# A change to a kernel

A Trainium2 kernel in raw Bass. Each change is traced through the code before it is run; then its result is given, and at the end why.

## The inputs

From the reference program:

~~~python
kernel_name = 'mk_prb_d1_jaxref_r8_c1e1c4'
~~~

The reference program's inputs, by name, type and shape:

~~~text
L0_attn_x: float32 [4, 512, 128]
L0_attn_Wq: float32 [128, 128]
L0_attn_Wk: float32 [128, 128]
L0_attn_Wv: float32 [128, 128]
L0_attn_Wo: float32 [128, 128]
L0_attn_W_down_kv: float32 [128, 32]
L0_attn_W_up_k: float32 [32, 128]
L0_attn_W_up_v: float32 [32, 128]
L0_ffn_Wr: float32 [8, 128]
L0_ffn_br: float32 [8]
L0_ffn_W1: float32 [8, 512, 128]
L0_ffn_b1: float32 [8, 512]
L0_ffn_W2: float32 [8, 128, 512]
L0_ffn_b2: float32 [8, 128]
L0_ffn_ln_w: float32 [128]
L0_ffn_ln_b: float32 [128]
~~~

## The kernel

This version passes the check below. Parts that the changes do not touch are left out, as marked.

~~~python
import concourse.bass as bass
from concourse import mybir
from contextlib import ExitStack
fp32 = mybir.dt.float32
bf16 = mybir.dt.bfloat16
i32 = mybir.dt.int32
ALU = mybir.AluOpType
ACT = mybir.ActivationFunctionType
AX = mybir.AxisListType
P = 128
B, S, D = 4, 512, 128
HEADS, HD = 16, 8
LATENT = 32
EXPERTS, F = 8, 512
QT = S // P
TILES = B * QT
PAIRS = B * HEADS
FC = F // P
CLAMP = 10000.0
SCALE = 1.0 / (float(D) ** 0.5 + 1e-8)
SLOTS = 2
SAFE = 64.0
GROUP = 4
GROUPS = PAIRS // GROUP
UNITS = 2 * PAIRS
# ... lines 26 to 31 stand in the diff
TOP = 2
WORK = 40
assert WORK >= (TOP * TILES * P + EXPERTS * (P - 1)) // P and WORK % 4 == 0
PANEL = 2 * F + D + FC
VW = HD + 1
def build(nc, x, wq, wk, wv, wo, w_down, w_up_k, w_up_v, w_router, b_router, w1, b1, w2, b2, ln_w, ln_b,
          decay, identity, fold, mend, head_ones, below, counting, out):
    with ExitStack() as ctx:
        def sb(name, shape, dt=fp32):
            return ctx.enter_context(nc.sbuf_tensor(name, shape, dt))
        def sem(name):
            return ctx.enter_context(nc.semaphore(name))
# ... lines 44 to 47 left out
        wq_sb, wk_sb, wv_sb, wq_cols = (early[:, n, :] for n in range(4))
        y_rows = early[:].rearrange("p (a c) d -> p a c d", a=2)
        wo_sb = sb("wo_sb", [D, D])
        wdown_sb = sb("wdown_sb", [D, LATENT])
        wup_sb = sb("wup_sb", [LATENT, 2, D])
        wkvT_sb = sb("wkvT_sb", [D, D])
        wlatT_sb = sb("wlatT_sb", [LATENT, D])
        wrec_sb = sb("wrec_sb", [D, 2, D])
        wr_sb = sb("wr_sb", [EXPERTS, D])
        wrT_sb = sb("wrT_sb", [D, EXPERTS])
        rows_sb = sb("rows_sb", [1, EXPERTS + 2 * D])
        rows_bc = sb("rows_bc", [P, EXPERTS + 2 * D])
        ones_row = sb("ones_row", [1, P])
        b1_sb = sb("b1_sb", [EXPERTS * FC, P])
        w_raw = sb("w_raw", [P, 2, EXPERTS * FC, P])
# ... lines 63 to 65 left out
        w1T, w2T, b2_wide, b1T = (panels[:, :, a:z] for a, z in ((0, F), (F, 2 * F), (2 * F, 2 * F + D), (2 * F + D, PANEL)))
# ... lines 67 to 70 left out
        ident = sb("ident", [P, P])
        stats = sb("stats", [P, TILES, 6])
        mv = sb("mv", [P, TILES, 2])
        std = sb("std", [P, TILES])
        rstd = sb("rstd", [P, TILES])
        shift = sb("shift", [P, TILES])
        newton = sb("newton", [P, 3, TILES])
        logits = sb("logits", [P, TILES, EXPERTS])
        rank = sb("rank", [P, TILES, EXPERTS])
        chosen = sb("chosen", [P, TOP, TILES, EXPERTS])
        first, second = chosen[:, 0], chosen[:, 1]
        pick = sb("pick", [P, TILES, EXPERTS])
        top = sb("top", [P, 8, TILES])
        below_sb = sb("below_sb", [P, P])
        all_ones = sb("all_ones", [P, P])
        counting_sb = sb("counting_sb", [P, WORK])
        ends = sb("ends", [P, 3, EXPERTS])
        out_heads = sb("out_heads", [P, S])
        running = out_heads[:, 0:2 * P].rearrange("p (a t e) -> p a t e", a=2, t=TILES)
        placed = out_heads[:, 2 * P:4 * P].rearrange("p (a t e) -> p a t e", a=TOP, t=TILES)
# ... lines 91 to 98 left out
        v_sb = sb("v_sb", [P, TILES, HEADS, VW])
# ... lines 100 to 110 left out
        k_norm_max = sb("k_norm_max", [HEADS, B])
        bound = sb("bound", [HEADS, B])
        bound_max = sb("bound_max", [HEADS, 1])
        verdict = sb("verdict", [1, 4])
        flag = sb("flag", [1, 1], i32)
        folded = sb("folded", [P, S])
        parts = sb("parts", [P, 2, PARTS, S], bf16)
        inv_fast = sb("inv_fast", [P, QT, GROUP, 1])
        stacked = sb("stacked", [P, 2, 2, HEADS, S], bf16)
# ... lines 120 to 122 left out
        def over(n, size, part=P):
            a = words[0:part, spot[0]:spot[0] + n * size].rearrange("p (n s) -> p n s", n=n)
# ... lines 125 to 127 left out
        q_head, k_head = over(SLOTS, S, HD), over(SLOTS, S, HD)
# ... lines 129 to 131 left out
        hidden = loose[:, 2 * P:2 * P + 2 * F].rearrange("p (a c s) -> p a c s", a=2, c=FC)
# ... lines 133 to 138 left out
        attnT = kT_sb[:].rearrange("p (t f) -> p t f", t=TILES)
        ps = ctx.enter_context(nc.psum_tensor("ps", [P, 8, 512], fp32))
        q_scr = nc.dram_tensor("q_scr", (PAIRS, HD, S), fp32, kind="Internal").ap()
        k_scr = nc.dram_tensor("k_scr", (PAIRS, HD, S), fp32, kind="Internal").ap()
# ... lines 143 to 149 stand in the diff
        ones_set, var_ready, std_ready, rstd_ready, xn_ready, xn_scaled = (
            sem(n) for n in ("ones_set", "var_ready", "std_ready", "rstd_ready", "xn_ready", "xn_scaled"))
        prep_psum, prep_copied, rows_copied = sem("prep_psum"), sem("prep_copied"), sem("rows_copied")
        xnT_psum, xnT_ready = sem("xnT_psum"), sem("xnT_ready")
        w1T_psum, w1T_ready, w2T_psum, w2T_ready = (sem(n) for n in ("w1T_psum", "w1T_ready", "w2T_psum", "w2T_ready"))
        qk_psum, v_psum, logits_psum, qk_ready, v_ready, logits_ready, ones_cast = (
            sem(n) for n in ("qk_psum", "v_psum", "logits_psum", "qk_ready", "v_ready", "logits_ready", "ones_cast"))
        gap_ready, gap_exp = sem("gap_ready"), sem("gap_exp")
        scores_ready, scores_read, max_ready, probs_ready = (
            sem(n) for n in ("scores_ready", "scores_read", "max_ready", "probs_ready"))
        probsT_psum, probsT_ready, attn_psum, attn_read = (
            sem(n) for n in ("probsT_psum", "probsT_ready", "attn_psum", "attn_read"))
        zeros_set, scr_zero, sel_ready, prefix_psum, slots_ready, owner_ready, scattered = (
            sem(n) for n in ("zeros_set", "scr_zero", "sel_ready", "prefix_psum", "slots_ready", "owner_ready", "scattered"))
        x_tile_in = [sem(f"x_tile_in{u}") for u in range(2)]
        y_out = [sem(f"y_out{u}") for u in range(2)]
        y_back = [sem(f"y_back{b}") for b in range(B)]
        xT_psum, xT_read, panel_ready, hT_psum, hidden_ready, y_psum, y_read = (
            sem(n) for n in ("xT_psum", "xT_read", "panel_ready", "hT_psum", "hidden_ready", "y_psum", "y_read"))
        combine_step, acc_ready = sem("combine_step"), sem("acc_ready")
        x_back = sem("x_back")
# ... lines 171 to 177 stand in the diff
            sem(n) for n in ("fast_scores", "fast_fixed", "fast_probs", "fast_used", "fast_out", "fast_heads",
                             "fast_outT", "fast_done"))
        fast_step, after_step = sem("fast_step"), sem("after_step")
        attnT_psum, attnT_ready, wo_psum, z_var, z_std, out_ready = (
            sem(n) for n in ("attnT_psum", "attnT_ready", "wo_psum", "z_var", "z_std", "out_ready"))
        def head_rows(ap, b):
            return ap[:, b * S:(b + 1) * S]
        def split(eng, waiter, then, b, sides):
            waiter.wait_ge(const_in, 48)
            for side in sides:
                kept = (qT_sb, kT_sb)[side]
                buf = folded[:]
                waiter.wait_ge(qk_ready, 2 * b + side + 1)
# ... lines 191 to 201 stand in the diff
        LOOP_FROM, LOOP_TO = 2, 9
        def expert_of(eng, i):
            return eng.value_load(owner[0:1, bass.ds(i, 1)] if not isinstance(i, int) else owner[0:1, i:i + 1],
                                  min_val=0, max_val=EXPERTS - 1)
        block = ctx.enter_context(nc.Block())
        @block.gpsimd
        def _(pool):
            steps = [0]
            def then(ins, signal=None):
                if signal is None:
                    steps[0] += 1
                    ins.then_inc(pool_step, 1)
# ... lines 214 to 227 stand in the diff
            for t in range(TILES):
                for c in range(TOP):
                    nc.gpsimd.indirect_dma_start(x_scr, bass.IndirectOffsetOnAxis(ap=slot_i[:, c, t:t + 1], axis=0),
                                                 xn[:, t, :], None).then_inc(scattered, 16)
            pool.wait_ge(flag_ready, 1)
            fast = pool.value_load(flag[0:1, 0:1], min_val=0, max_val=1)
            with pool.If(fast == 1):
                for b in range(2, B):
                    split(nc.gpsimd, pool, then, b, (0, 1))
            for u in range(2):
                pool.wait_ge(y_out[u], WORK // 4 * 16)
            pool.wait_ge(scattered, TOP * TILES * 16)
            for t in range(TILES):
                for c in range(TOP):
                    nc.gpsimd.indirect_dma_start(gathered[:, c, t, :], None, y_scr,
                                                 bass.IndirectOffsetOnAxis(ap=slot_i[:, c, t:t + 1], axis=0)).then_inc(y_back[t // QT], 16)
            for b in range(B):
                pool.wait_ge(y_back[b], TOP * QT * 16)
                tiles = slice(b * QT, (b + 1) * QT)
                for c in range(TOP):
                    nc.gpsimd.tensor_tensor(gathered[:, c, tiles, :], gathered[:, c, tiles, :],
                                            top[:, 6 + c, tiles].unsqueeze(2).to_broadcast([P, QT, D]), ALU.mult).then_inc(combine_step, 1)
                pool.wait_ge(combine_step, b * (TOP + 1) + TOP)
                nc.gpsimd.tensor_tensor(gathered[:, 0, tiles, :], gathered[:, 0, tiles, :], gathered[:, 1, tiles, :],
                                        ALU.add).then_inc(combine_step, 1)
                pool.wait_ge(combine_step, b * (TOP + 1) + TOP + 1)
                nc.gpsimd.tensor_tensor(acc[:, tiles, :], acc[:, tiles, :], gathered[:, 0, tiles, :], ALU.add).then_inc(acc_ready, 1)
        @block.sync
        def _(sp):
            for b in range(B):
                sp.dma_start(x_sb[:, b * QT:(b + 1) * QT, :],
# ... lines 259 to 265 stand in the diff
            for dst, src in ((ones_f[:], head_ones), (fold_sb[:], fold), (mend_sb[:], mend)):
                sp.dma_start(dst, src).then_inc(const_in, 16)
            sp.dma_start(w1_sb, w1.rearrange("e (c p) h -> p (e c) h", p=P)).then_inc(w1_in, 16)
            sp.dma_start(w2_sb.rearrange("p (e c) f -> p e (c f)", c=FC),
                         w2.rearrange("e h f -> h e f")).then_inc(w2_in, 16)
            for dst, src in ((wo_sb[:], wo), (below_sb[:], below), (counting_sb[:], counting),
                             (b2_wide, b2.unsqueeze(0).to_broadcast([P, EXPERTS, D]))):
                sp.dma_start(dst, src).then_inc(late_in, 16)
            sp.wait_ge(zeroed, 1)
# ... lines 275 to 281 stand in the diff
                                             parts[:, side, part, :]).then_inc(rows_in[b % 2], 16)
            stack_rows(0)
            sp.wait_ge(zeros_set, 1)
            sp.dma_start(x_scr.rearrange("(j p) d -> p j d", p=P), zeros[:].unsqueeze(1).to_broadcast([P, WORK, D])).then_inc(scr_zero, 16)
            stack_rows(1)
            sp.wait_ge(flag_ready, 1)
            fast = sp.value_load(flag[0:1, 0:1], min_val=0, max_val=1)
            for b in range(2):
                sp.wait_ge(rows_in[b], len(PRODUCTS) * 2 * 16)
            with sp.If(fast == 1):
                for b in range(2, B):
                    sp.wait_ge(fast_scores, 2 * (b - 1) * UNITS // B)
                    stack_rows(b)
            with sp.Else():
                sp.wait_ge(qk_ready, 2 * B)
                sp.dma_start(decay_sb, decay.rearrange("(t p) k -> p t k", p=P)).then_inc(decay_in, 16)
                for sc, src in ((q_scr, qT_sb), (k_scr, kT_sb)):
                    for b in range(B):
                        sp.dma_start(sc[b * HEADS:(b + 1) * HEADS].rearrange("h d s -> d h s"),
                                     head_rows(src, b)).then_inc(scratch_out, 16)
                sp.wait_ge(scratch_out, 2 * B * 16)
                def load_head(pair, u):
                    sp.dma_start(q_head[:, u:u + 1, :], q_scr[bass.ds(pair, 1)].rearrange("a d s -> d a s")).then_inc(head_in[u], 16)
                    sp.dma_start(k_head[:, u:u + 1, :], k_scr[bass.ds(pair, 1)].rearrange("a d s -> d a s")).then_inc(head_in[u], 16)
                for u in range(SLOTS):
                    load_head(u, u)
                with sp.Fori(0, PAIRS // SLOTS - 1) as m:
                    n = m * SLOTS
                    for u in range(SLOTS):
                        sp.wait_ge(scores_ready, (n + (u + 1)) * QT)
                        load_head(n + (SLOTS + u), u)
            sp.wait_ge(v_psum, B)
            sp.wait_ge(logits_psum, 1)
            for b in range(B):
                sp.dma_start(x_again[:, b * QT:(b + 1) * QT, :], x[b].rearrange("(t p) d -> p t d", p=P)).then_inc(x_back, 16)
            for t in range(TILES):
                sp.wait_ge(out_ready, t + 1)
                sp.dma_start(out[t // QT, (t % QT) * P:(t % QT + 1) * P, :], z[:, t, :]).then_inc(stored, 16)
# ... lines 320 to 337 stand in the diff
                for t in range(QT):
                    last = nc.tensor.transpose(ps[:, 4 + b, t * P:(t + 1) * P], xn[:, b * QT + t, :], ident[:])
                last.then_inc(xnT_psum, 1)
            def project(b):
                tok, base = slice(b * S, (b + 1) * S), b % 2 * 4
                if b < 2:
                    pe.wait_ge(prep_copied, 5)
                    pe.wait_ge(xnT_ready, 3 if b else 1)
                else:
                    pe.wait_ge(xnT_ready, b + 1)
                    pe.wait_ge(qk_ready, 2 * (b - 1))
                    pe.wait_ge(v_ready, b - 1)
                nc.tensor.matmul(ps[:, base, :], wq_cols, xnT[:, tok], start=True, stop=True)
                nc.tensor.matmul(ps[:, base + 1, :], wrec_sb[:, 0, :], xnT[:, tok], start=True, stop=True).then_inc(qk_psum, 1)
                for t in range(QT):
                    tile = xnT[:, (b * QT + t) * P:(b * QT + t + 1) * P]
                    last = nc.tensor.matmul(ps[:, base + 2, t * D:(t + 1) * D], tile, wrec_sb[:, 1, :], start=True, stop=True)
                last.then_inc(v_psum, 1)
            def norms(b):
# ... lines 357 to 359 left out
                if b:
                    pe.wait_ge(norms_read, b)
                for side in range(2):
                    last = nc.tensor.matmul(ps[32 * side:32 * side + HEADS, 7, :], ones_b[:], squares[:, side, :],
# ... lines 364 to 367 left out
            pe.wait_ge(rows_copied, 1)
            for t in range(TILES):
                last = nc.tensor.matmul(ps[:, 3, t * EXPERTS:(t + 1) * EXPERTS], xnT[:, t * P:(t + 1) * P], wrT_sb[:],
                                        start=True, stop=True)
            last.then_inc(logits_psum, 1)
            project(1)
            for b in range(2, B):
                norms(b - 2)
# ... lines 376 to 388 stand in the diff
            pe.wait_ge(logits_ready, 1)
            for e in range(2):
                turn_weights(e)
            pe.wait_ge(checks_ready, 1)
            nc.tensor.transpose(ps[0:1, 5, 0:P], all_finite[:], ident[:])
# ... lines 394 to 410 stand in the diff
                    group, half, g = n // (2 * GROUP), n // GROUP % 2, n % GROUP
                    b, h = divmod(group * GROUP + g, HEADS)
                    if n % (UNITS // B) == 0:
# ... lines 414 to 420 left out
                def outputs(quad, k):
# ... lines 422 to 428 left out
                    for g in range(GROUP):
                        b, h = divmod(group * GROUP + g, HEADS)
                        last = nc.tensor.matmul(ps[32 * g:32 * g + VW, OUT_BANK, :], v_sb[:, b * QT + tile, h, :],
                                                probs_fast[:, quad % 2, g, k * S:(k + 1) * S],
                                                start=first_tile, stop=last_tile)
                    if k == 1:
                        last.then_inc(fast_used, 1)
                def turn(group):
# ... lines 437 to 444 stand in the diff
                def attend(part):
                    units, quads, groups = (range(part * m // 2, (part + 1) * m // 2) for m in (UNITS, QUADS, GROUPS))
                    for n in range(units[0], units[-1] + 1 + 3 * GROUP):
# ... lines 448 to 458 left out
            with pe.Else():
# ... lines 460 to 463 left out
                def transposes(s):
                    for k in range(QT):
                        last = nc.tensor.transpose(ps[:, 2 + s, k * P:(k + 1) * P], probs[:, s, k * P:(k + 1) * P], ident[:])
                    last.then_inc(probsT_psum, 1)
                def pair_outputs(b, h, s):
                    for k in range(QT):
                        last = nc.tensor.matmul(ps[:, 4 + s, 0:HD], probsT[:, s, k * P:(k + 1) * P],
                                                v_sb[:, bass.ds(b * QT + k, 1), bass.ds(h, 1), 0:HD], start=(k == 0), stop=(k == QT - 1))
                    last.then_inc(attn_psum, 1)
                with pe.Fori(0, B) as b, pe.Fori(0, HEADS // SLOTS) as m:
                    n = b * HEADS + m * SLOTS
# ... lines 475 to 485 left out
            def step(q, u):
                i = 4 * q + u
                if live(i):
# ... lines 489 to 491 left out
                    nc.tensor.transpose(ps[:, 4 + u % 2, 0:P], x_rows[:, u // 2, u % 2, :], ident[:]).then_inc(xT_psum, 1)
# ... lines 493 to 504 left out
                if live(i):
# ... lines 506 to 508 left out
                    for c in range(FC):
                        last = nc.tensor.matmul(ps[:, 7, 0:D], hidden[:, u % 2, c, :],
                                                panel[:, (u - 2) % 4, F + c * D:F + (c + 1) * D],
                                                start=(c == 0), stop=(c == FC - 1))
# ... lines 513 to 523 left out
            for b in range(B):
                for t in range(QT):
                    last = nc.tensor.transpose(ps[:, b, t * P:(t + 1) * P],
                                               attn[:, b * QT + t, :, :].rearrange("p h d -> p (h d)"), ident[:])
                last.then_inc(attnT_psum, 1)
            for b in range(B):
                pe.wait_ge(attnT_ready, b + 1)
                for t in range(QT):
                    last = nc.tensor.matmul(ps[:, 4 + b, t * D:(t + 1) * D], attnT[:, b * QT + t, :], wo_sb[:],
                                            start=True, stop=True)
# ... lines 534 to 558 stand in the diff
                act.wait_ge(xnT_psum, b + 1)
                nc.scalar.copy(xnT[:, b * S:(b + 1) * S], ps[:, 4 + b, :]).then_inc(xnT_ready, 1)
            for b in range(B):
                tok, base = slice(b * S, (b + 1) * S), b % 2 * 4
                act.wait_ge(qk_psum, b + 1)
                if b:
                    act.wait_ge(norms_psum, b)
                for side, (kept, scale) in enumerate(((qT_sb, SCALE), (kT_sb, 1.0))):
# ... lines 567 to 577 stand in the diff
            fast = act.value_load(flag[0:1, 0:1], min_val=0, max_val=1)
            with act.If(fast == 1):
                def attend(part):
                    for n in range(part * UNITS // 2, (part + 1) * UNITS // 2):
# ... lines 582 to 588 left out
            with act.Else():
                with act.Fori(0, PAIRS) as n:
                    for t in range(QT):
# ... lines 592 to 597 left out
                        nc.scalar.copy(probsT[:, s, :], ps[:, 2 + s, :]).then_inc(probsT_ready, 1)
            act.wait_ge(scattered, TOP * TILES * 16)
# ... lines 600 to 633 left out
            for b in range(B):
                act.wait_ge(attnT_psum, b + 1)
                nc.scalar.copy(attnT[:, b * QT:(b + 1) * QT, :], ps[:, b, :].rearrange("p (t f) -> p t f", t=QT)).then_inc(attnT_ready, 1)
            act.wait_ge(z_var, 1)
            nc.scalar.activation(std[:], newton[:, 0, :], ACT.Sqrt).then_inc(z_std, 1)
        @block.vector
        def _(v):
            steps = [0]
            split_done = [0]
            def then(ins, signal=None):
                if signal is None:
                    steps[0] += 1
                    ins.then_inc(dve, 1)
                    v.wait_ge(dve, steps[0])
                else:
                    ins.then_inc(signal, 1)
                    split_done[0] += 1
                    v.wait_ge(signal, split_done[0])
            def refine_rstd(var, eps, waits, signal, done):
                then(nc.vector.tensor_scalar(newton[:, 0, :], var, eps, None, ALU.add))
                nc.vector.tensor_copy(newton[:, 1, :], newton[:, 0, :]).then_inc(signal, 1)
                v.wait_ge(done, 1)
                then(nc.vector.reciprocal(rstd[:], std[:]))
                then(nc.vector.tensor_tensor(newton[:, 2, :], rstd[:], rstd[:], ALU.mult))
                then(nc.vector.tensor_tensor(newton[:, 2, :], newton[:, 2, :], newton[:, 0, :], ALU.mult))
                then(nc.vector.tensor_scalar(newton[:, 2, :], newton[:, 2, :], -0.5, 1.5, ALU.mult, ALU.add))
                then(nc.vector.tensor_tensor(rstd[:], rstd[:], newton[:, 2, :], ALU.mult))
            nc.vector.memset(ones_row[:], 1.0).then_inc(ones_set, 1)
            for e in range(EXPERTS):
                last = nc.vector.memset(rank[:, :, e:e + 1], float(EXPERTS - e))
# ... lines 664 to 672 left out
            refine_rstd(mv[:, :, 1], 1e-5, None, var_ready, std_ready)
            nc.vector.scalar_tensor_tensor(shift[:], mv[:, :, 0], -1.0, rstd[:], ALU.mult, ALU.mult).then_inc(rstd_ready, 1)
            for b in range(B):
                for t in range(b * QT, b * QT + 2):
                    nc.vector.tensor_scalar(xn[:, t, :], x_sb[:, t, :], mv[:, t, 0:1], rstd[:, t:t + 1],
                                            ALU.subtract, ALU.mult).then_inc(xn_ready, 1)
            v.wait_ge(const_in, 48)
            nc.vector.tensor_copy(ones_b[:], ones_f[:]).then_inc(ones_cast, 1)
# ... lines 681 to 712 stand in the diff
            then(nc.vector.memset(ps[:, OUT_BANK, :], 0.0))
            v.wait_ge(squares_ready, 2 * B)
            then(nc.vector.tensor_scalar(finite[:], square_sums[:], 1e30, None, ALU.is_le))
            v.wait_ge(norms_read, B)
            then(nc.vector.tensor_reduce(all_finite[:], finite[:], AX.X, ALU.min))
            then(nc.vector.tensor_copy(k_norm_max[:], norm_max[32:32 + HEADS, :]))
            then(nc.vector.tensor_tensor(bound[:], norm_max[0:HEADS, :], k_norm_max[:], ALU.mult))
            nc.vector.tensor_reduce(bound_max[:], bound[:], AX.X, ALU.max).then_inc(checks_ready, 1)
            v.wait_ge(checks_psum, 1)
            then(nc.vector.tensor_reduce(verdict[:, 0:1], ps[0:1, 5, 0:P], AX.X, ALU.min))
            then(nc.vector.tensor_reduce(verdict[:, 1:2], ps[0:1, 5, P:P + HEADS], AX.X, ALU.max))
            then(nc.vector.tensor_scalar(verdict[:, 2:3], verdict[:, 1:2], SAFE * SAFE, None, ALU.is_le))
            nc.vector.tensor_tensor(flag[:], verdict[:, 2:3], verdict[:, 0:1], ALU.mult).then_inc(flag_ready, 1)
            v.wait_ge(gap_exp, 1)
            v.wait_ge(late_in, 4 * 16)
# ... lines 728 to 758 stand in the diff
                                         counting_sb[0:1, :].unsqueeze(2).to_broadcast([1, WORK, EXPERTS]), ALU.is_le))
            then(nc.vector.tensor_reduce(owner_sum[:], owner_f, AX.X, ALU.add))
            nc.vector.tensor_scalar(owner[:], owner_sum[:], float(EXPERTS - 1), None, ALU.min).then_inc(owner_ready, 1)
            v.wait_ge(flag_ready, 1)
            fast = v.value_load(flag[0:1, 0:1], min_val=0, max_val=1)
            with v.If(fast == 1):
                v.wait_ge(const_in, 48)
                def heads(group):
# ... lines 767 to 769 left out
                    nc.vector.tensor_copy(out_heads[:], ps[:, OUT_BANK, :]).then_inc(fast_heads, 1)
                def normalise(group):
                    b, h = divmod(group * GROUP, HEADS)
# ... lines 773 to 775 left out
                    turned = ps[:, TURN_BANK, :].rearrange("p (t g w) -> p t g w", t=QT, g=GROUP)
                    nc.vector.reciprocal(inv_fast[:], turned[:, :, :, HD:VW]).then_inc(fast_step, 1)
                    v.wait_ge(fast_step, group + 1)
                    nc.vector.tensor_tensor(attn[:, b * QT:(b + 1) * QT, h:h + GROUP, :], turned[:, :, :, 0:HD],
                                            inv_fast[:].to_broadcast([P, QT, GROUP, HD]), ALU.mult).then_inc(fast_done, 1)
                def attend(part):
                    units, groups = (range(part * m // 2, (part + 1) * m // 2) for m in (UNITS, GROUPS))
                    for n in range(units[0], units[-1] + 1 + 3 * GROUP):
                        if n in units:
                            half = n // GROUP % 2
                            for k, tile in enumerate(HALVES[half]):
                                wide = (tile + 1) * P
                                v.wait_ge(fast_scores, 2 * n + k + 1)
                                scores = ps[:, 2 * (n % SCORE_SLOTS) + k, 0:wide]
                                last = nc.vector.tensor_tensor(scores, scores, mend_sb[:, S - wide:], ALU.mult)
# ... lines 791 to 798 left out
            with v.Else():
                v.wait_ge(decay_in, 16)
                base = 0
                LOOP = 3
                with v.Fori(0, B) as b, v.Fori(0, HEADS) as h:
                    n = b * HEADS + h
                    for t in range(QT):
# ... lines 806 to 810 left out
                        nc.vector.tensor_tensor(decayed[:, s, :], clipped[:, s, :], decay_sb[:, t, :], ALU.mult).then_inc(gen_step, 1)
                        v.wait_ge(gen_step, step * LOOP + (base + 1))
                        nc.vector.tensor_reduce(row_max[:, s:s + 1], decayed[:, s, :], AX.X, ALU.max).then_inc(gen_step, 1)
                        v.wait_ge(gen_step, step * LOOP + (base + 2))
                        nc.vector.tensor_scalar(neg_max[:, s:s + 1], row_max[:, s:s + 1], -1.0, None, ALU.mult).then_inc(max_ready, 1)
                        v.wait_ge(probs_ready, step + 1)
                        nc.vector.reciprocal(inv_sum[:, s:s + 1], row_sum[:, s:s + 1]).then_inc(gen_step, 1)
                        v.wait_ge(gen_step, step * LOOP + (base + 3))
                        v.wait_ge(attn_psum, step + 1)
                        nc.vector.tensor_scalar(attn[:, bass.ds(b * QT + t, 1), bass.ds(h, 1), :], ps[:, 4 + s, 0:HD].unsqueeze(1).unsqueeze(1), inv_sum[:, s:s + 1], None,
                                                ALU.mult).then_inc(attn_read, 1)
            def step(q, u):
# ... lines 823 to 833 left out
                if live(i):
# ... lines 835 to 838 left out
                    nc.vector.tensor_tensor(y_rows[:, at // 2, at % 2, :], ps[:, 7, 0:D], panel[:, at, 2 * F:2 * F + D],
                                            ALU.add).then_inc(y_read, 1)
# ... lines 841 to 861 left out
            wide = lambda a: rows_bc[:, None, EXPERTS + a * D:EXPERTS + (a + 1) * D].to_broadcast([P, TILES, D])
# ... lines 863 to 867 left out
            for t in range(TILES):
                nc.vector.tensor_tensor(z[:, t, :], ps[:, 4 + t // QT, (t % QT) * D:(t % QT + 1) * D], z[:, t, :],
                                        ALU.add).then_inc(out_ready, 1)
# ... lines 871 to 896 left out
~~~

## The check

Each version is built for the chip and then run in the instruction-level simulator with its race detector on. The run must end, and the outputs must be finite and agree with the reference within bounds. A version can fail by a data race, a semaphore race, a deadlock, NaN or inf, wrong values, a read of memory that it has not written, or a refusal by the build. The simulator fills memory that was never written with NaN and refuses most reads of bytes that still belong to an earlier tile. The race detector takes semaphore waits and drains, with what follows from them, as order. Queue order serves between TensorE's matmuls and transposes, except in the row-tile case below; on another engine it does not order a compute instruction's write after an earlier compute instruction's read, whatever the distance. It also counts as data races, when nothing orders them, two engines on one PSUM bank and 32-partition quadrant, reads included; two matmuls from different row tiles of one tiling mode into one bank and quadrant; and two Pool instructions in which different Q7 cores both read or both write the same 16 partitions, the cores being counted from each operand's start partition. A wait on an engine's compute instruction covers its earlier compute instructions. Most reads of SBUF or PSUM bytes last written under another tensor's name are refused, padding included.

## Change 1, to the kernel above

~~~diff
--- before.py
+++ after.py
@@ -26,6 +26,7 @@
 QUADS = UNITS // GROUP
 SCORE_SLOTS = 3
 OUT_BANK, TURN_BANK = 6, 7
+WEIGHT_BANKS = ((0, 1), (2, 4))
 HALVES = ((0, 3), (1, 2))
 PARTS = 3
 PRODUCTS = [(0, 0), (0, 1), (1, 0), (0, 2), (2, 0), (1, 1)]
@@ -143,7 +144,7 @@
         x_scr = nc.dram_tensor("x_scr", (WORK * P, D), fp32, kind="Internal").ap()
         y_scr = nc.dram_tensor("y_scr", (WORK * P, D), fp32, kind="Internal").ap()
         x_in = [sem(f"x_in{b}") for b in range(B)]
-        first_in, late_in, w1_in, w2_in, decay_in = (sem(n) for n in ("first_in", "late_in", "w1_in", "w2_in", "decay_in"))
+        chain_in, first_in, late_in, w1_in, w2_in, decay_in = (sem(n) for n in ("chain_in", "first_in", "late_in", "w1_in", "w2_in", "decay_in"))
         scratch_out, stored = sem("scratch_out"), sem("stored")
         head_in = [sem(f"head_in{u}") for u in range(SLOTS)]
         dve, gen_step = sem("dve_step"), sem("gen_step")
@@ -171,7 +172,7 @@
         const_in, zeroed, v_ones = sem("const_in"), sem("zeroed"), sem("v_ones")
         squares_ready, norms_psum, norms_read, checks_ready, checks_psum, flag_ready = (
             sem(n) for n in ("squares_ready", "norms_psum", "norms_read", "checks_ready", "checks_psum", "flag_ready"))
-        parts_ready = sem("parts_ready")
+        parts_ready = [sem("q_parts_ready"), sem("k_parts_ready")]
         rows_in = [sem(f"rows_in{u}") for u in range(2)]
         pool_step = sem("pool_step")
         fast_scores, fast_fixed, fast_probs, fast_used, fast_out, fast_heads, fast_outT, fast_done = (
@@ -191,11 +192,11 @@
                 if b:
                     waiter.wait_ge(rows_in[(b - 1) % 2], len(PRODUCTS) * 2 * 16 * ((b - 1) // 2 + 1))
                 then(eng.tensor_tensor(buf, kept[:, b * S:(b + 1) * S], fold_sb[:, side, :], ALU.mult))
-                then(eng.tensor_copy(parts[:, side, 0, :], buf), parts_ready)
+                then(eng.tensor_copy(parts[:, side, 0, :], buf), parts_ready[side])
                 then(eng.tensor_tensor(buf, buf, parts[:, side, 0, :], ALU.subtract))
-                then(eng.tensor_copy(parts[:, side, 1, :], buf), parts_ready)
+                then(eng.tensor_copy(parts[:, side, 1, :], buf), parts_ready[side])
                 then(eng.tensor_tensor(parts[:, side, 2, :], buf, parts[:, side, 1, :],
-                                       ALU.subtract), parts_ready)
+                                       ALU.subtract), parts_ready[side])
         def live(i, start=0):
             return not isinstance(i, int) or start <= i < WORK
         LAG = 3
@@ -214,14 +215,15 @@
                     pool.wait_ge(pool_step, steps[0])
                 else:
                     ins.then_inc(signal, 1)
-                    done[0] += 1
-                    pool.wait_ge(signal, done[0])
-            done = [2 * PARTS]
+                    done[signal.name] += 1
+                    pool.wait_ge(signal, done[signal.name])
+            done = {parts_ready[0].name: PARTS, parts_ready[1].name: 0}
             nc.gpsimd.memset(zeros[:], 0.0).then_inc(zeros_set, 1)
             nc.gpsimd.memset(all_ones[:], 1.0).then_inc(zeros_set, 1)
             nc.gpsimd.memset(words, 0.0).then_inc(zeroed, 1)
             nc.gpsimd.memset(v_sb[:, :, :, HD:VW], 1.0).then_inc(v_ones, 1)
-            pool.wait_ge(parts_ready, 2 * PARTS)
+            split(nc.gpsimd, pool, then, 0, (1,))
+            pool.wait_ge(parts_ready[0], PARTS)
             split(nc.gpsimd, pool, then, 1, (0, 1))
             pool.wait_ge(slots_ready, 1)
             pool.wait_ge(scr_zero, 16)
@@ -259,7 +261,9 @@
                              x[b].rearrange("(t p) d -> p t d", p=P)).then_inc(x_in[b], 16)
             row = lambda a: a.rearrange("(a n) -> a n", a=1)
             for dst, src in ((ident[:], identity), (wk_sb, wk), (wv_sb, wv), (wdown_sb[:], w_down),
-                             (wup_sb[:, 0, :], w_up_k), (wup_sb[:, 1, :], w_up_v), (wq_sb, wq), (wr_sb[:], w_router),
+                             (wup_sb[:, 0, :], w_up_k), (wup_sb[:, 1, :], w_up_v)):
+                sp.dma_start(dst, src).then_inc(chain_in, 16)
+            for dst, src in ((wq_sb, wq), (wr_sb[:], w_router),
                              (b1_sb[:], b1.rearrange("e (c p) -> (e c) p", p=P)), (rows_sb[0:1, 0:EXPERTS], row(b_router)),
                              (rows_sb[0:1, EXPERTS:EXPERTS + D], row(ln_w)), (rows_sb[0:1, EXPERTS + D:], row(ln_b))):
                 sp.dma_start(dst, src).then_inc(first_in, 16)
@@ -275,7 +279,7 @@
             def stack_rows(b):
                 for side in range(2):
                     for part in range(PARTS):
-                        sp.wait_ge(parts_ready, (b * 2 + side) * PARTS + part + 1)
+                        sp.wait_ge(parts_ready[side], b * PARTS + part + 1)
                         for n, product in enumerate(PRODUCTS):
                             if product[side] == part:
                                 sp.dma_start(stacked[n * HD:(n + 1) * HD, side, b % 2, :, :],
@@ -320,18 +324,19 @@
             sp.wait_ge(stored, TILES * 16)
         @block.tensor
         def _(pe):
-            pe.wait_ge(first_in, 12 * 16)
-            pe.wait_ge(ones_set, 1)
+            pe.wait_ge(chain_in, 6 * 16)
             nc.tensor.matmul(ps[:, 0, 0:D], wk_sb, ident[:], start=True, stop=False)
             nc.tensor.matmul(ps[:, 0, 0:D], wv_sb, ident[:], start=False, stop=True).then_inc(prep_psum, 1)
-            nc.tensor.transpose(ps[:, 3, 0:EXPERTS], wr_sb[:], ident[0:EXPERTS, 0:EXPERTS])
-            nc.tensor.transpose(ps[:, 3, 8:40], b1_sb[:], ident[0:32, 0:32])
-            nc.tensor.matmul(ps[:, 3, 40:40 + EXPERTS + 2 * D], ones_row[:], rows_sb[:], start=True, stop=True).then_inc(prep_psum, 1)
             pe.wait_ge(prep_copied, 1)
             nc.tensor.matmul(ps[0:LATENT, 1, 0:D], wdown_sb[:], wkvT_sb[:], start=True, stop=True).then_inc(prep_psum, 1)
             pe.wait_ge(prep_copied, 2)
             nc.tensor.matmul(ps[:, 2, 0:2 * D], wlatT_sb[:], wup_sb[:].rearrange("l a d -> l (a d)"),
                              start=True, stop=True).then_inc(prep_psum, 1)
+            pe.wait_ge(first_in, 6 * 16)
+            pe.wait_ge(ones_set, 1)
+            nc.tensor.transpose(ps[:, 3, 0:EXPERTS], wr_sb[:], ident[0:EXPERTS, 0:EXPERTS])
+            nc.tensor.transpose(ps[:, 3, 8:40], b1_sb[:], ident[0:32, 0:32])
+            nc.tensor.matmul(ps[:, 3, 40:40 + EXPERTS + 2 * D], ones_row[:], rows_sb[:], start=True, stop=True).then_inc(prep_psum, 1)
             for b in range(B):
                 pe.wait_ge(xn_ready, (b + 1) * QT // 2)
                 pe.wait_ge(xn_scaled, (b + 1) * QT // 2)
@@ -376,13 +381,25 @@
                 project(b)
             norms(B - 2)
             norms(B - 1)
+            pe.wait_ge(sel_ready, 1)
+            pe.wait_ge(zeros_set, 2)
+            pe.wait_ge(late_in, 4 * 16)
+            nc.tensor.matmul(ps[:, 3, 0:P], below_sb[:], pick[:].rearrange("p t e -> p (t e)"), start=True, stop=False, skip_group_check=True)
+            for t in range(TILES - 1):
+                nc.tensor.matmul(ps[:, 3, (t + 1) * EXPERTS:P].rearrange("p (t e) -> p t e", e=EXPERTS), all_ones[:],
+                                 pick[:, t:t + 1, :].to_broadcast([P, TILES - 1 - t, EXPERTS]),
+                                 start=False, stop=(t == TILES - 2), skip_group_check=True)
+            for t in range(TILES):
+                last = nc.tensor.matmul(ps[:, 3, P:P + EXPERTS], all_ones[:], pick[:, t, :], start=(t == 0), stop=(t == TILES - 1),
+                                        skip_group_check=True)
+            last.then_inc(prefix_psum, 1)
             def turn_weights(e):
                 for n, (src, loaded, done, read) in enumerate(((w1_sb, w1_in, w1T_psum, w1T_ready), (w2_sb, w2_in, w2T_psum, w2T_ready))):
                     pe.wait_ge(loaded, 16)
                     if e >= 2:
                         pe.wait_ge(read, e - 1)
                     for c in range(FC):
-                        last = nc.tensor.transpose(ps[:, 2 * n + e % 2, c * P:(c + 1) * P], src[:, e * FC + c, :], ident[:])
+                        last = nc.tensor.transpose(ps[:, WEIGHT_BANKS[n][e % 2], c * P:(c + 1) * P], src[:, e * FC + c, :], ident[:])
                     last.then_inc(done, 1)
             pe.wait_ge(qk_ready, 2 * B)
             pe.wait_ge(v_ready, B)
@@ -394,17 +411,10 @@
             nc.tensor.transpose(ps[0:1, 5, P:P + HEADS], bound_max[:], ident[0:HEADS, 0:HEADS]).then_inc(checks_psum, 1)
             for e in range(2, EXPERTS):
                 turn_weights(e)
-            pe.wait_ge(sel_ready, 1)
-            pe.wait_ge(zeros_set, 2)
-            pe.wait_ge(late_in, 4 * 16)
-            pe.wait_ge(norms_read, B)
-            for n, left in enumerate((below_sb, all_ones)):
-                last = nc.tensor.matmul(ps[:, TURN_BANK, n * P:(n + 1) * P], left[:], pick[:].rearrange("p t e -> p (t e)"),
-                                        start=True, stop=True)
-            last.then_inc(prefix_psum, 1)
             pe.wait_ge(w1T_ready, EXPERTS)
             pe.wait_ge(w2T_ready, EXPERTS)
             pe.wait_ge(flag_ready, 1)
+            pe.wait_ge(slots_ready, 1)
             fast = pe.value_load(flag[0:1, 0:1], min_val=0, max_val=1)
             with pe.If(fast == 1):
                 def scores(n):
@@ -437,8 +447,6 @@
                     pe.wait_ge(fast_heads, group + 1)
                     if group:
                         pe.wait_ge(fast_done, group)
-                    else:
-                        pe.wait_ge(slots_ready, 1)
                     for t in range(QT):
                         last = nc.tensor.transpose(ps[:, TURN_BANK, t * P:(t + 1) * P], out_heads[:, t * P:(t + 1) * P], ident[:])
                     last.then_inc(fast_outT, 1)
@@ -534,25 +542,26 @@
                 last.then_inc(wo_psum, 1)
         @block.scalar
         def _(act):
+            act.wait_ge(var_ready, 1)
+            nc.scalar.activation(std[:], newton[:, 0, :], ACT.Sqrt).then_inc(std_ready, 1)
             act.wait_ge(prep_psum, 1)
             nc.scalar.copy(wkvT_sb[:], ps[:, 0, 0:D]).then_inc(prep_copied, 1)
+            act.wait_ge(prep_psum, 2)
+            nc.scalar.copy(wlatT_sb[:], ps[0:LATENT, 1, 0:D]).then_inc(prep_copied, 1)
             act.wait_ge(prep_psum, 3)
-            nc.scalar.copy(wlatT_sb[:], ps[0:LATENT, 1, 0:D]).then_inc(prep_copied, 1)
-            act.wait_ge(var_ready, 1)
-            nc.scalar.activation(std[:], newton[:, 0, :], ACT.Sqrt).then_inc(std_ready, 1)
-            act.wait_ge(prep_psum, 4)
             nc.scalar.copy(wrec_sb[:, 0, :].rearrange("p (d h) -> p d h", h=HEADS), ps[:, 2, 0:D].rearrange("p (h d) -> p d h", d=HD))
             nc.scalar.copy(wrec_sb[:, 1, :], ps[:, 2, D:2 * D]).then_inc(prep_copied, 1)
-            nc.scalar.copy(wrT_sb[:], ps[:, 3, 0:EXPERTS])
-            nc.scalar.copy(b1T, ps[:, 3, 8:40].rearrange("p (e c) -> p e c", c=FC)).then_inc(prep_copied, 1)
-            nc.scalar.copy(wq_cols.rearrange("p (d h) -> p d h", h=HEADS), wq_sb.rearrange("p (h d) -> p d h", d=HD)).then_inc(prep_copied, 1)
-            nc.scalar.copy(rows_bc[:], ps[:, 3, 40:40 + EXPERTS + 2 * D]).then_inc(rows_copied, 1)
-            act.wait_ge(rstd_ready, 1)
             def scale_tokens(b):
                 for t in range(b * QT + 2, b * QT + QT):
                     nc.scalar.activation(xn[:, t, :], x_sb[:, t, :], ACT.Identity, scale=rstd[:, t:t + 1],
                                          bias=shift[:, t:t + 1]).then_inc(xn_scaled, 1)
+            act.wait_ge(rstd_ready, 1)
             scale_tokens(0)
+            act.wait_ge(prep_psum, 4)
+            nc.scalar.copy(wq_cols.rearrange("p (d h) -> p d h", h=HEADS), wq_sb.rearrange("p (h d) -> p d h", d=HD)).then_inc(prep_copied, 1)
+            nc.scalar.copy(wrT_sb[:], ps[:, 3, 0:EXPERTS])
+            nc.scalar.copy(b1T, ps[:, 3, 8:40].rearrange("p (e c) -> p e c", c=FC)).then_inc(prep_copied, 1)
+            nc.scalar.copy(rows_bc[:], ps[:, 3, 40:40 + EXPERTS + 2 * D]).then_inc(rows_copied, 1)
             for b in range(B):
                 if b + 1 < B:
                     scale_tokens(b + 1)
@@ -567,11 +576,14 @@
                     nc.scalar.activation(squares[:, side, :], ps[:, base + side, :], ACT.Square, scale=scale,
                                          accum_out=square_sums[:, 2 * b + side:2 * b + side + 1]).then_inc(squares_ready, 1)
                     nc.scalar.mul(kept[:, tok], ps[:, base + side, :], scale).then_inc(qk_ready, 1)
+                act.wait_ge(v_psum, b + 1)
+                nc.scalar.copy(v_sb[:, b * QT:(b + 1) * QT, :, 0:HD],
+                               ps[:, base + 2, :].rearrange("p (k h d) -> p k h d", k=QT, h=HEADS)).then_inc(v_ready, 1)
             for e in range(EXPERTS):
                 act.wait_ge(w1T_psum, e + 1)
                 nc.scalar.copy(w1T[:, e, :], ps[:, e % 2, :]).then_inc(w1T_ready, 1)
                 act.wait_ge(w2T_psum, e + 1)
-                nc.scalar.copy(w2T[:, e, :], ps[:, 2 + e % 2, :]).then_inc(w2T_ready, 1)
+                nc.scalar.copy(w2T[:, e, :], ps[:, WEIGHT_BANKS[1][e % 2], :]).then_inc(w2T_ready, 1)
             act.wait_ge(gap_ready, 1)
             nc.scalar.activation(top[:, 5, :], top[:, 4, :], ACT.Exp).then_inc(gap_exp, 1)
             act.wait_ge(flag_ready, 1)
@@ -681,32 +693,26 @@
             def norm_maxima(b):
                 v.wait_ge(norms_psum, b + 1)
                 nc.vector.tensor_reduce(norm_max[:, b:b + 1], ps[0:32 + HEADS, 7, :], AX.X, ALU.max).then_inc(norms_read, 1)
-            for b in range(B):
-                v.wait_ge(v_psum, b + 1)
-                nc.vector.tensor_copy(v_sb[:, b * QT:(b + 1) * QT, :, 0:HD],
-                                      ps[:, b % 2 * 4 + 2, :].rearrange("p (k h d) -> p k h d", k=QT, h=HEADS)).then_inc(v_ready, 1)
-                if b == 0:
-                    split(nc.vector, v, then, 0, (0, 1))
-                if b == 1:
-                    v.wait_ge(logits_psum, 1)
-                    v.wait_ge(rows_copied, 1)
-                    nc.vector.tensor_tensor(logits[:], ps[:, 3, 0:TILES * EXPERTS].rearrange("p (t e) -> p t e", t=TILES),
-                                            rows_bc[:, None, 0:EXPERTS].to_broadcast([P, TILES, EXPERTS]), ALU.add).then_inc(logits_ready, 1)
-                    v.wait_ge(logits_ready, 1)
-                    def top_one(values, largest, onehot):
-                        ranks = top[:, 2, :]
-                        then(nc.vector.tensor_reduce(largest, values, AX.X, ALU.max))
-                        then(nc.vector.tensor_tensor(pick[:], values, largest.unsqueeze(2).to_broadcast([P, TILES, EXPERTS]), ALU.is_equal))
-                        then(nc.vector.tensor_tensor(pick[:], pick[:], rank[:], ALU.mult))
-                        then(nc.vector.tensor_reduce(ranks, pick[:], AX.X, ALU.max))
-                        then(nc.vector.tensor_tensor(onehot, rank[:], ranks.unsqueeze(2).to_broadcast([P, TILES, EXPERTS]), ALU.is_equal))
-                    top_one(logits[:], top[:, 0, :], first)
-                    then(nc.vector.scalar_tensor_tensor(logits[:], first, -3.0e38, logits[:], ALU.mult, ALU.add))
-                    top_one(logits[:], top[:, 1, :], second)
-                    nc.vector.tensor_tensor(top[:, 4, :], top[:, 1, :], top[:, 0, :], ALU.subtract).then_inc(gap_ready, 1)
-                    nc.vector.tensor_tensor(pick[:], first, second, ALU.add).then_inc(sel_ready, 1)
-                if b >= 2:
-                    norm_maxima(b - 2)
+            split(nc.vector, v, then, 0, (0,))
+            for b in range(2):
+                norm_maxima(b)
+            v.wait_ge(logits_psum, 1)
+            v.wait_ge(rows_copied, 1)
+            nc.vector.tensor_tensor(logits[:], ps[:, 3, 0:TILES * EXPERTS].rearrange("p (t e) -> p t e", t=TILES),
+                                    rows_bc[:, None, 0:EXPERTS].to_broadcast([P, TILES, EXPERTS]), ALU.add).then_inc(logits_ready, 1)
+            v.wait_ge(logits_ready, 1)
+            def top_one(values, largest, onehot):
+                ranks = top[:, 2, :]
+                then(nc.vector.tensor_reduce(largest, values, AX.X, ALU.max))
+                then(nc.vector.tensor_tensor(pick[:], values, largest.unsqueeze(2).to_broadcast([P, TILES, EXPERTS]), ALU.is_equal))
+                then(nc.vector.tensor_tensor(pick[:], pick[:], rank[:], ALU.mult))
+                then(nc.vector.tensor_reduce(ranks, pick[:], AX.X, ALU.max))
+                then(nc.vector.tensor_tensor(onehot, rank[:], ranks.unsqueeze(2).to_broadcast([P, TILES, EXPERTS]), ALU.is_equal))
+            top_one(logits[:], top[:, 0, :], first)
+            then(nc.vector.scalar_tensor_tensor(logits[:], first, -3.0e38, logits[:], ALU.mult, ALU.add))
+            top_one(logits[:], top[:, 1, :], second)
+            nc.vector.tensor_tensor(top[:, 4, :], top[:, 1, :], top[:, 0, :], ALU.subtract).then_inc(gap_ready, 1)
+            nc.vector.tensor_tensor(pick[:], first, second, ALU.add).then_inc(sel_ready, 1)
             for b in range(2, B):
                 norm_maxima(b)
             v.wait_ge(v_ready, B)
@@ -728,31 +734,22 @@
             then(nc.vector.tensor_scalar(top[:, 6, :], top[:, 5, :], 1.0, None, ALU.add))
             then(nc.vector.reciprocal(top[:, 6, :], top[:, 6, :]))
             then(nc.vector.tensor_tensor(top[:, 7, :], top[:, 5, :], top[:, 6, :], ALU.mult))
-            wide = [P, TILES, EXPERTS]
-            tile_counts = ps[:, TURN_BANK, P:2 * P].rearrange("p (t e) -> p t e", t=TILES)
-            in_tile = ps[:, TURN_BANK, 0:P].rearrange("p (t e) -> p t e", t=TILES)
             v.wait_ge(prefix_psum, 1)
-            then(nc.vector.tensor_copy(running[:, 0], tile_counts))
-            for n, reach in enumerate((1, 2, 4, 8)):
-                old, new = running[:, n % 2], running[:, (n + 1) % 2]
-                nc.vector.tensor_copy(new[:, 0:reach, :], old[:, 0:reach, :])
-                then(nc.vector.tensor_tensor(new[:, reach:, :], old[:, reach:, :], old[:, 0:TILES - reach, :], ALU.add))
-            then(nc.vector.tensor_scalar(running[:, 1, :, 0], counting_sb[:, 0:TILES], float(P), None, ALU.mult))
-            then(nc.vector.tensor_tensor(placed[:, 0].rearrange("p t e -> p (t e)").rearrange("p (e t) -> p e t", e=EXPERTS),
-                                         running[:, 1, :, 0].unsqueeze(1).to_broadcast([P, EXPERTS, TILES]),
-                                         running[:, 0, TILES - 1, :].unsqueeze(2).to_broadcast([P, EXPERTS, TILES]), ALU.is_lt))
-            then(nc.vector.tensor_reduce(ends[:, 2, :], placed[:, 0].rearrange("p t e -> p (t e)").rearrange("p (e t) -> p e t", e=EXPERTS), AX.X, ALU.add))
+            multiples, over_them = running[:, 0, :, 0], placed[:, 0].rearrange("p t e -> p (t e)").rearrange("p (e t) -> p e t", e=EXPERTS)
+            nc.vector.tensor_copy(ends[:, 0, :], ps[:, 3, P:P + EXPERTS])
+            then(nc.vector.tensor_scalar(multiples, counting_sb[:, 0:TILES], float(P), None, ALU.mult))
+            then(nc.vector.tensor_tensor(over_them, multiples.unsqueeze(1).to_broadcast([P, EXPERTS, TILES]),
+                                         ends[:, 0, :].unsqueeze(2).to_broadcast([P, EXPERTS, TILES]), ALU.is_lt))
+            then(nc.vector.tensor_reduce(ends[:, 2, :], over_them, AX.X, ALU.add))
             then(nc.vector.tensor_copy(ends[:, 0, :], ends[:, 2, :]))
             for n, reach in enumerate((1, 2, 4)):
                 old, new = ends[:, n % 2], ends[:, (n + 1) % 2]
                 nc.vector.tensor_copy(new[:, 0:reach], old[:, 0:reach])
                 then(nc.vector.tensor_tensor(new[:, reach:], old[:, reach:], old[:, 0:EXPERTS - reach], ALU.add))
             then(nc.vector.tensor_tensor(ends[:, 2, :], ends[:, 1, :], ends[:, 2, :], ALU.subtract))
-            then(nc.vector.tensor_tensor(running[:, 0], running[:, 0], tile_counts, ALU.subtract))
-            then(nc.vector.tensor_tensor(running[:, 0], running[:, 0], in_tile, ALU.add))
-            then(nc.vector.scalar_tensor_tensor(running[:, 0], ends[:, 2, :].unsqueeze(1).to_broadcast(wide), float(P),
-                                                running[:, 0], ALU.mult, ALU.add))
-            then(nc.vector.tensor_tensor(placed, chosen[:], running[:, 0].unsqueeze(1).to_broadcast([P, TOP, TILES, EXPERTS]), ALU.mult))
+            then(nc.vector.scalar_tensor_tensor(running[:, 1], ends[:, 2, :].unsqueeze(1).to_broadcast([P, TILES, EXPERTS]), float(P),
+                                                ps[:, 3, 0:P].rearrange("p (t e) -> p t e", t=TILES), ALU.mult, ALU.add))
+            then(nc.vector.tensor_tensor(placed, chosen[:], running[:, 1].unsqueeze(1).to_broadcast([P, TOP, TILES, EXPERTS]), ALU.mult))
             then(nc.vector.tensor_reduce(slot_f[:], placed, AX.X, ALU.add))
             nc.vector.tensor_copy(slot_i[:], slot_f[:]).then_inc(slots_ready, 1)
             then(nc.vector.tensor_tensor(owner_f, ends[0:1, 1, :].unsqueeze(1).to_broadcast([1, WORK, EXPERTS]),
~~~

### Trace

1. Hunks in order.
- `WEIGHT_BANKS = ((0, 1), (2, 4))`: the banks for turning w1 and w2.
- `chain_in`: a new semaphore that splits `first_in`.
- `parts_ready` becomes a list of two semaphores, one per side.
- `split`: signals `parts_ready[side]`.
- Pool: `done` is a dict keyed by `signal.name`; `split(..., 0, (1,))` is new on Pool, before a wait on `parts_ready[0]`.
- SP: the first loads go in two loops; `stack_rows` waits per side.
- PE: the prep order changes; the prefix matmuls move to bank 3 after `norms(B - 1)`; turned weights use the new banks; `slots_ready` is waited for before the branch instead of inside `turn`.
- ACT: `std` comes first, the prep copies are reordered, and ACT takes over the `v_sb` copy.
- DVE: the v copies go; `split` covers side 0 only; the slot arithmetic is shortened.

2. Load counts. The `chain_in` loop has ident, wk, wv, wdown and two halves of wup, six transfers, and PE waits `6 * 16`. The `first_in` loop has wq, wr, b1 and three rows, also six, and PE waits `6 * 16` before the bank 3 transposes. ACT reads `wq_sb` only after `prep_psum` 4, whose matmul follows PE's `first_in` wait. Closed.

3. Prep order. `prep_psum` now runs: 1 for bank 0, 2 for bank 1, 3 for bank 2, 4 for bank 3. ACT waits 1, 2, 3, 4 before reading those banks. `prep_copied` runs wkvT 1, wlatT 2, wrec 3, wq_cols 4, b1T 5, so `pe.wait_ge(prep_copied, 5)` in `project` still covers all. ACT now waits first for `var_ready`, which depends on x loads and DVE statistics, so no PE result is needed there. Closed.

4. Does the v copy on ACT deadlock with `project` and `norms`? ACT b=0 reaches `v_ready` 1 after `v_psum` 1. PE runs project(1), norms(0), then project(2), which needs `qk_ready` 2 and `v_ready` 1: both are met. ACT b=1 needs `norms_psum` 1, from norms(0). norms(1) needs `norms_read` 1, which is `norm_maxima(0)` on DVE, after its split of side 0. norms(3) needs `norms_read` 3, which comes after DVE's selection; that selection needs only logits and rows. Then `sel_ready` frees the prefix matmuls. No cycle.

5. Prefix matmuls in bank 3. The first, with `start=True`, writes columns 0:128 (16 tiles of 8 experts). For t=0 the output is columns 8:128, shaped [128, 15, 8], against a broadcast [128, 15, 8]; t=7 covers 64:128 with 8 tiles; t=14 covers 120:128 with one tile. Together these give tile prefix plus in-tile prefix. The count group then starts at columns 128:136 with `start=(t == 0)`. The Trainium skill's PSUM page says a first matmul clears bits over the whole bank but not data; columns 0:128 receive no further accumulation, so their sums stay. The logits in bank 3 were read by DVE before `sel_ready`, and ACT's reads precede `rows_copied`, which PE waited on. Closed.

6. Who uses bank 3 next? The turned weights go to 0, 1, 2 and 4. Bank 4 last held q of b=3, and `pe.wait_ge(qk_ready, 2 * B)` covers it; bank 2 is covered by `v_ready` B. Checks use bank 5, the norms bank 7. The score slots can reach bank 3 (slot 1, k=1), but PE waits `slots_ready` 1 first, and DVE's last bank 3 read precedes that increment. DVE reaches `slots_ready` through `checks_psum`, `gap_exp` and `prefix_psum`, none of which lies behind PE's new wait. Closed.

7. DVE slot arithmetic. `ends[:, 0, :]` is copied from the counts without a wait of its own, but the next `then` waits on a later DVE increment, which covers earlier ones. `multiples` sits in `running[:, 0]`, and the result goes to `running[:, 1]`, so they are disjoint. The `scalar_tensor_tensor` has one PSUM input, with the other in SBUF. Closed.

8. Semaphore counts of the split. DVE's side 0 raises `parts_ready[0]` 1..3 with waits 1..3. Pool's dict starts at 3 for side 0 and 0 for side 1; its b=0 side 1 raises `parts_ready[1]` to 3. Pool waits `parts_ready[0]` at 3 before split 1. SP waits `b * PARTS + part + 1` per side. Each count has one incrementing engine at a time. Closed.

9. Which scratch does the split use now that two engines run it at b=0? The code has `buf = folded[:]`, and `folded = sb("folded", [P, S])` has no side or engine axis. DVE runs `split(nc.vector, v, then, 0, (0,))`: it writes `buf` from `kept` times fold, copies it to part 0, subtracts into `buf`, copies to part 1, subtracts to part 2. Pool runs `split(nc.gpsimd, pool, then, 0, (1,))`: the same sequence, on the same bytes of `folded`.

10. Does anything order those two runs? DVE waits `const_in` 48 and `qk_ready` 1. Pool waits `const_in` 48 and `qk_ready` 2. The `rows_in` wait is under `if b:`, so it is skipped at b=0. ACT raises `qk_ready` 1 after side 0's mul and 2 after side 1's square and mul, with no wait on DVE's split between them. Pool's wait on `parts_ready[0]` comes after its split of side 1, so it guards only split 1. Before the change Pool waited for all `2 * PARTS` signals of DVE before touching `folded`; that wait is the one that went.

11. Could Pool's earlier queue supply an order? Its preceding instructions are memsets of `zeros`, `all_ones`, `words` and the ones columns of `v_sb`; none waits on DVE's split. DVE's `then` waits name only `dve` and `parts_ready[0]`, neither raised by Pool before its own split ends. Pool's write of `folded` and DVE's writes and reads of it are therefore unordered in both directions. The Trainium skill's architecture page says engines run in parallel and synchronise only through semaphores, and that unsynced access to the same memory is a real hazard.

12. Remaining place: Pool's ones columns `HD:VW` and ACT's `0:HD` in `v_sb` are disjoint. Closed.

13. Weighing. The only fault found is `folded`, shared by DVE side 0 and Pool side 1 at b=0 with no wait between them. It exists on every schedule as an unordered pair, and a race detector based on waits meets it early, before any wrong score could reach an output. No cycle or illegal operand precedes it in the printed lines. The forecast is a data race on `folded`.

Verdict before the run: it fails with a data race (chance of passing: 4 in 100).

### Result

The version failed with a data race.

~~~text
RaceCondition: Single-core race (core 0)
WRITE(folded) without proper synchronization with prior op READ(folded) which is DVE instruction #60, but this WRITE is only synchronized with DVE instructions through #57.
Prior Instruction I-2864 : DVE TensorCopy wait:S[dve_step]>=10 out=[dt.bfloat16@parts_set:[[3072, 128], [1, 512]]] in=[dt.float32@folded_set:[[512, 128], [1, 512]]]  update:S[q_parts_ready]++1
Current Instruction I-58 :  PL TensorTensor wait:S[qk_ready]>=2 out=[dt.float32@folded_set:[[512, 128], [1, 512]]] in=[dt.float32@kT_sb_set:[[2048, 128], [1, 512]], dt.float32@fold_sb_set+512:[[1024, 128], [1, 512]]] op=AluOpType.mult  update:S[pool_step]++1
~~~

## Trying a fix

Step 9 of the trace found this fault and steps 10 and 11 the missing order: DVE #60, I-2864, reads `folded` raising `q_parts_ready`; Pool I-58 overwrites it after only `qk_ready` 2. A repair needs separate scratch; idle `out_heads` gives it without another allocation.

~~~diff
--- before.py
+++ after.py
@@ -188,5 +188,5 @@
             for side in sides:
                 kept = (qT_sb, kT_sb)[side]
-                buf = folded[:]
+                buf = out_heads[:] if b == 0 and side else folded[:]
                 waiter.wait_ge(qk_ready, 2 * b + side + 1)
                 if b:
@@ -736,4 +736,5 @@
             then(nc.vector.tensor_tensor(top[:, 7, :], top[:, 5, :], top[:, 6, :], ALU.mult))
             v.wait_ge(prefix_psum, 1)
+            v.wait_ge(parts_ready[1], PARTS)
             multiples, over_them = running[:, 0, :, 0], placed[:, 0].rearrange("p t e -> p (t e)").rearrange("p (e t) -> p e t", e=EXPERTS)
             nc.vector.tensor_copy(ends[:, 0, :], ps[:, 3, P:P + EXPERTS])
~~~

Both sides of batch 0 now use different bytes. Pool's return to `folded` follows `parts_ready[0]` 3, and DVE's later writes through `running` and `placed` follow Pool's third side 1 signal. That signal needs nothing from those DVE writes, so no cycle appears, and later Pool increments follow its own wait on 3. The remaining risk is an early use of `out_heads` in a left-out line, or a fault hidden behind this one; the printed lines show neither. Chance of passing: 86 in 100.

The patched version passed the check.

The run confirms that separate scratch for Pool's side 1 at `b` = 0, with DVE's wait on `parts_ready[1]`, removes the race; no run tested either hunk alone, and the patched version was not run on a chip. The patch cures the fault and keeps both splits free to overlap. It gives up some freedom: DVE's slot arithmetic now waits for Pool's split. By the printed lines, handing `out_heads` to DVE's side 0 instead would need no such wait. Nor does a repair need separate scratch, as the text before the run says: Pool's wait on `parts_ready[0]`, placed before its split of side 1, would also order the two uses of `folded`, at the price of their overlap (not run).

## Why change 1 failed

The deciding rule is in the message, and the Trainium skill's architecture page agrees: engines order only through semaphores, so a shared scratch buffer needs a wait that puts the second engine's first write after the first engine's last use.

The passing kernel had the same shared `buf`. There DVE did both sides, and `pool.wait_ge(parts_ready, 2 * PARTS)` preceded Pool's first use.

A chip could mix the two sides' values, so it could be harmed too (not run).

The trace in hindsight. Steps 9 to 11 decided it, and they hold. The recount agrees: six and six loads, prefix columns 8:128, 64:128 and 120:128, and side counts 1 to 3. The patched version keeps the prep order, the `WEIGHT_BANKS`, the bank 3 prefix sums, ACT's `v_sb` copy and the per-side counts, and it passes, so the doubts closed in steps 2 to 8 and 12 stay closed for the simulator. The trace named no second fault, and the run showed none.

To carry over. When work that ran on one engine is divided between two, list the scratch buffers its helper captures. For each shared one, either give the engines separate bytes, or find a wait that orders the first engine's last use before the second engine's first write; a wait placed after that write does not serve.
